# A change to a kernel

A Trainium2 kernel in Tile for eight cores. Each change is traced through the code before it is run; then its result is given, and at the end why.

## The inputs

From the reference program:

~~~python
kernel_name = 'mk_adj_resnorm_d2_adj_r2_ea862b'
~~~

The reference program's inputs, by name, type and shape, before any split over the cores:

~~~text
x: bfloat16 [4096, 256]
adj: bfloat16 [4096, 4096]
L0_gnn_W1: bfloat16 [256, 256]
L0_gnn_b1: bfloat16 [256]
L0_gnn_asrc1: bfloat16 [256]
L0_gnn_adst1: bfloat16 [256]
L0_gnn_W2: bfloat16 [256, 256]
L0_gnn_b2: bfloat16 [256]
L0_gnn_asrc2: bfloat16 [256]
L0_gnn_adst2: bfloat16 [256]
L1_gnn_wq0: bfloat16 [256, 256]
L1_gnn_bq0: bfloat16 [256]
L1_gnn_wk0: bfloat16 [256, 256]
L1_gnn_bk0: bfloat16 [256]
L1_gnn_wv0: bfloat16 [256, 256]
L1_gnn_bv0: bfloat16 [256]
L1_gnn_wres: bfloat16 [256, 256]
L1_gnn_bres: bfloat16 [256]
L1_gnn_wq1: bfloat16 [256, 256]
L1_gnn_bq1: bfloat16 [256]
L1_gnn_wk1: bfloat16 [256, 256]
L1_gnn_bk1: bfloat16 [256]
L1_gnn_wv1: bfloat16 [256, 256]
L1_gnn_bv1: bfloat16 [256]
~~~

## The kernel

This version passes the check below. Parts that the changes do not touch are left out, as marked.

~~~python
from contextlib import ExitStack
import concourse.bass as bass
import concourse.tile as tile
from concourse import mybir
BF = mybir.dt.bfloat16
F32 = mybir.dt.float32
ALU = mybir.AluOpType
ACTF = mybir.ActivationFunctionType
AX = mybir.AxisListType
GROUPS = [list(range(8))]
SAFE = 30.0
XW = 272
def input_shard_spec():
    return {"adj": (("core_a", "core_b", "hbm"), None)}
def kernel(tc, ins, outs):
    with ExitStack() as es:
        _body(tc, tc.nc, ins, outs[0], es)
def _weave(fg, bg, per):
    bg = iter(bg)
    for _ in fg:
        for _ in range(per):
            f = next(bg, None)
            if f is not None:
                f()
    for f in bg:
        f()
def _body(tc, nc, ins, out, es):
    V, S, G, T = nc.vector, nc.scalar, nc.gpsimd, nc.tensor
    keep = es.enter_context(tc.sbuf_pool(name="keep", bufs=1))
    work = es.enter_context(tc.sbuf_pool(name="work", bufs=2))
    ps_big = es.enter_context(tc.psum_pool(name="ps_big", bufs=2))
    ps_tp = es.enter_context(tc.psum_pool(name="ps_tp", bufs=2))
    ps_mi = es.enter_context(tc.psum_pool(name="ps_mi", bufs=2))
    def K(shape, dt, name):
        return keep.tile(shape, dt, name=name)
    def tp_tile():
        return ps_tp.tile([128, 1024], BF, name="tp")
    def mi_tile():
        return ps_mi.tile([128, 512], F32, name="mi")
    def big_tile():
        return ps_big.tile([128, 1024], F32, name="big")
    adjT = K([128, 4, 8, 512], BF, "adjT")
    h1a = [K([128, 8, XW], BF, f"h1a{r}") for r in range(4)]
    ident = K([128, 128], BF, "ident")
    ones = K([128, 128], BF, "ones")
    xown = K([128, 4, 256], BF, "xown")
# ... lines 47 to 53 stand in the diff
    pid = nc.sync.partition_id()
    G.memset(ident[:], 0.0)
    G.affine_select(out=ident[:], in_=ident[:], compare_op=ALU.not_equal, fill=1.0, base=0,
                    pattern=[[-1, 128]], channel_multiplier=1)
    G.memset(ones[:], 1.0)
    g_mask = ExitStack()
    gat = g_mask.enter_context(tc.sbuf_pool(name="gat", bufs=1))
    g_x = ExitStack()
    gx = g_x.enter_context(tc.sbuf_pool(name="gx", bufs=1))
    g_st = ExitStack()
    wst = es.enter_context(tc.sbuf_pool(name="wst", bufs=1, side="right"))
    early = g_st.enter_context(tc.sbuf_pool(name="early", bufs=1, side="right"))
    stage = g_st.enter_context(tc.sbuf_pool(name="stage", bufs=3, side="right"))
    defer1 = g_st.enter_context(tc.sbuf_pool(name="defer1", bufs=8, side="right"))
    mask = gat.tile([128, 4, 8, 512], BF, name="mask")
    h0a = [gx.tile([128, 8, XW], BF, name=f"h0a{r}") for r in range(4)]
# ... lines 70 to 80 stand in the diff
        nc.sync.dma_start(out=t[:], in_=ins[name][:].partition_broadcast(128))
        return t
    def load_wx(name):
        t = early.tile([128, 2, 258], BF, name="wx_" + name)
        nc.sync.dma_start(out=t[:, :, 0:256], in_=ins[name].rearrange("(c p) d -> p c d", p=128))
        return t
    def load_col(name):
        t = K([128, 2], BF, "c_" + name)
        nc.sync.dma_start(out=t[:], in_=ins[name].rearrange("(c p) -> p c", p=128), allow_slow_non_contiguous=True)
        return t
    nc.sync.dma_start(out=xown[:], in_=ins["x"][bass.ds(pid * 512, 512), :].rearrange("(r p) d -> p r d", p=128))
    W1 = load_wx("L0_gnn_W1")
    a1s, a1d, b1b = load_bc("L0_gnn_asrc1"), load_bc("L0_gnn_adst1"), load_bc("L0_gnn_b1")
    stages = []
    for R in range(8):
        st = stage.tile([128, 4, 512], BF, name="st")
        nc.sync.dma_start(out=st[:], in_=ins["adj"].rearrange("(r p) j -> p r j", p=128)[:, :, R * 512:(R + 1) * 512])
        stages.append(st)
        if R == 1:
            W2 = load_wx("L0_gnn_W2")
            a2s, a2d, b2b = load_bc("L0_gnn_asrc2"), load_bc("L0_gnn_adst2"), load_bc("L0_gnn_b2")
        if R == 0:
            adiag = early.tile([128, 4, 128], BF, name="adiag")
            for r in range(4):
                nc.sync.dma_start(out=adiag[:, r, :],
                                  in_=ins["adj"][r * 128:(r + 1) * 128, bass.ds(pid * 512 + r * 128, 128)])
    wq = [load_w(f"L1_gnn_wq{i}", wst) for i in range(2)]
    wk = [load_w(f"L1_gnn_wk{i}", wst) for i in range(2)]
# ... lines 109 to 116 stand in the diff
            for k, a in enumerate((a_s, a_d)):
                junk = work.tile([128, 256], F32, name="y4", bufs=4)
                V.scalar_tensor_tensor(out=junk[:], in0=Wm[:, c, 0:256], scalar=1.0, in1=a[:], op0=ALU.mult,
                                       op1=ALU.mult, accum_out=wc[:, c, k:k + 1])
        lo = K([128, 2, 2], BF, "wlo" + tag)
        V.tensor_copy(out=Wm[:, :, 256:258], in_=wc[:])
        V.tensor_tensor(out=lo[:], in0=wc[:], in1=Wm[:, :, 256:258], op=ALU.subtract)
        return lo
    def score_rows(Wm, lo, tag):
        wh = K([128, 2, 2], F32, "wh" + tag)
        wl = K([128, 2, 2], F32, "wl" + tag)
        V.tensor_copy(out=wh[:], in_=Wm[:, :, 256:258])
        V.tensor_copy(out=wl[:], in_=lo[:])
        rep = K([128, 2, 2, 128], BF, "wrep" + tag)
        for k in range(2):
            for c in range(2):
                S.activation(out=rep[:, k, c, :], in_=ones[:], func=ACTF.Copy, scale=(wh if k == 0 else wl)[:, c, 1:2])
        return rep
    def linear(Wm, lo, bb, xT, hs):
        ps = mi_tile()
        for c in range(2):
            T.matmul(ps[:, 0:258], xT[:, c, :], Wm[:, c, :], start=(c == 0), stop=False)
        for c in range(2):
            T.matmul(ps[:, 256:258], xT[:, c, :], lo[:, c, :], start=False, stop=(c == 1))
        V.tensor_tensor(out=hs[:, 0:256], in0=ps[:, 0:256], in1=bb[:], op=ALU.add)
        V.tensor_copy(out=scores_of(hs), in_=ps[:, 256:258])
    def scores_of(rows):
        return rows[..., 258:262].bitcast(F32)
    def tpose(src):
        tp = tp_tile()
        for c in range(2):
            T.transpose(tp[:, c * 128:(c + 1) * 128], src[:, c * 128:(c + 1) * 128], ident[:])
        return tp[:, 0:256].rearrange("p (c r) -> p c r", c=2)
    def ecopy(eng, out, in_):
        if eng is S:
            S.copy(out=out, in_=in_)
        else:
            eng.tensor_copy(out=out, in_=in_)
    def gather(cc, sem, dst, src):
        i32 = mybir.dt.int32
        inc = cc.remote_dma_broadcast_einops(dst.bitcast(i32), src.bitcast(i32), remote_sem=sem,
                                             repeat="R p f -> S p R f")
        cc.wait_inc(sem, inc, acquire=[dst])
    def flatT(t):
        return t.rearrange("p c i -> p (c i)")
    cc_stack = ExitStack()
    cc = cc_stack.enter_context(tc.collective(
        replica_groups=GROUPS, sems=8, shared_outs=[t[:] for t in h0a + h1a]))
    sems = list(cc.sems)
    def gat_g(xT4, rep, tag):
        ps = mi_tile()
        n = 0
        for c in range(2):
            for k in range(2):
                T.matmul(ps[:], rep[:, k, c, :], xT4[:, :, c, :], start=(n == 0), stop=(n == 3))
                n += 1
        Gt = gat.tile([128, 512], BF, name="G" + tag)
        S.activation(out=Gt[:], in_=ps[:], func=ACTF.Exp, scale=0.8)
        return Gt, ps
    def adj_block(b, eng=S):
        R, rr = b // 2, b % 2
        tp = tp_tile().rearrange("p (a i) -> p a i", a=2)
        for k in range(2):
            r = rr * 2 + k
            for rt in range(4):
                T.transpose(tp[:, k, rt * 128:(rt + 1) * 128], stages[R][:, rt, r * 128:(r + 1) * 128], ident[:])
        ecopy(eng, adjT[:, rr * 2:rr * 2 + 2, R, :], tp)
    def mask_block(b):
        R, rr = b // 2, b % 2
        V.tensor_scalar(out=mask[:, rr * 2:rr * 2 + 2, R, :], in0=adjT[:, rr * 2:rr * 2 + 2, R, :], scalar1=0.0,
                        scalar2=None, op0=ALU.not_equal)
    g_order = ExitStack()
    g_order.enter_context(tc.manual_schedule())
    G.memset(h0s[:, :, 256:XW], 1.0)
    xoT = early.tile([128, 4, 2, 128], BF, name="xoT")
# ... lines 192 to 207 stand in the diff
            junk = work.tile([128, 256], F32, name="y4", bufs=4)
            V.scalar_tensor_tensor(out=junk[:, 0:128], in0=adiag[:, r, :], scalar=1.0, in1=ident[:], op0=ALU.mult,
                                   op1=ALU.mult, accum_out=adj0[:, r:r + 1])
        V.tensor_scalar(out=adj0[:], in0=adj0[:], scalar1=0.0, scalar2=None, op0=ALU.is_equal)
    def gat_diag(sc, tag):
        ug = K([128, 3, 4], F32, "ug" + tag)
        S.activation(out=ug[:, 0, :], in_=sc[:, :, 0], func=ACTF.Exp)
        S.activation(out=ug[:, 1, :], in_=sc[:, :, 0], func=ACTF.Exp, scale=0.2)
        S.activation(out=ug[:, 2, :], in_=sc[:, :, 1], func=ACTF.Exp, scale=0.8)
        V.tensor_tensor(out=ug[:, 0, :], in0=ug[:, 0, :], in1=ug[:, 2, :], op=ALU.mult)
        V.tensor_tensor(out=ug[:, 0, :], in0=ug[:, 0, :], in1=ug[:, 1, :], op=ALU.max)
        V.tensor_tensor(out=ug[:, 0, :], in0=ug[:, 0, :], in1=adj0[:], op=ALU.mult)
        Dg = gat.tile([128, 4, 128], BF, name="Dg" + tag)
        for r in range(4):
            S.activation(out=Dg[:, r, :], in_=ident[:], func=ACTF.Copy, scale=ug[:, 0, r:r + 1])
        return Dg
    def key_factors(uv, gmx, ha, r):
        s = scores_of(ha[r])
        S.activation(out=uv[:, 0, r, :], in_=s[:, :, 0], func=ACTF.Exp)
        S.activation(out=uv[:, 1, r, :], in_=s[:, :, 0], func=ACTF.Exp, scale=0.2)
        S.mul(out=uv[:, 2, r, :], in_=s[:, :, 0], mul=0.8)
        S.mul(out=uv[:, 3, r, :], in_=s[:, :, 0], mul=0.2)
        V.tensor_reduce(out=gmx[:, r:r + 1], in_=s, axis=AX.XY, op=ALU.max, apply_absolute_value=True)
    def guard(maxes, tag):
        m = K([128, 1], F32, "gm" + tag)
        V.tensor_reduce(out=m[:], in_=maxes, axis=AX.X, op=ALU.max)
        ok = K([128, 1], BF, "gok" + tag)
        V.tensor_scalar(out=ok[:], in0=m[:], scalar1=SAFE, scalar2=None, op0=ALU.is_le)
# ... lines 236 to 243 stand in the diff
        nm = work.tile([128, 3, 4], F32, name="slow_m", bufs=1)
        V.tensor_copy(out=sd[:, 0, :], in_=sc[:, :, 1])
        V.tensor_scalar(out=sd[:, 1, :], in0=sc[:, :, 1], scalar1=0.2, scalar2=None, op0=ALU.mult)
        V.tensor_tensor(out=sd[:, 2, :], in0=sc[:, :, 0], in1=sc[:, :, 1], op=ALU.add)
        V.scalar_tensor_tensor(out=sd[:, 2, :], in0=sd[:, 2, :], scalar=0.2, in1=sd[:, 2, :], op0=ALU.mult, op1=ALU.max)
        V.tensor_scalar(out=nm[:, 0, :], in0=sd[:, 2, :], scalar1=-1.0, scalar2=None, op0=ALU.mult)
        def steps(use):
            with tc.For_i(0, 8) as R:
                bc = mi_tile()
                for r in range(4):
                    for q in range(2):
                        dg = work.tile([128, 128], BF, name="slow_d", bufs=2)
                        V.tensor_scalar(out=dg[:], in0=ident[:], scalar1=hl[q][:, r, bass.ds(R, 1)], scalar2=None,
                                        op0=ALU.mult)
                        T.matmul(bc[:, r * 128:(r + 1) * 128], ones[:], dg[:], start=(q == 0), stop=(q == 1))
                for rt in range(4):
                    S.activation(out=a[:], in_=bc[:], func=ACTF.Identity, bias=sd[:, 1, rt:rt + 1], scale=0.2)
                    V.scalar_tensor_tensor(out=a[:], in0=bc[:], scalar=sd[:, 0, rt:rt + 1], in1=a[:], op0=ALU.add,
                                           op1=ALU.max)
                    tp = tp_tile()
                    for r in range(4):
                        m = work.tile([128, 128], BF, name="slow_d", bufs=2)
                        V.tensor_copy(out=m[:], in_=mask[:, r, bass.ds(R, 1), rt * 128:(rt + 1) * 128]
                                      .rearrange("p a i -> p (a i)"))
                        T.transpose(tp[:, r * 128:(r + 1) * 128], m[:], ident[:])
                    pen = work.tile([128, 512], BF, name="E", bufs=6)
                    V.tensor_scalar(out=pen[:], in0=tp[:, 0:512], scalar1=-1.0, scalar2=1e30, op0=ALU.add, op1=ALU.mult)
                    V.tensor_tensor(out=a[:], in0=a[:], in1=pen[:], op=ALU.add)
                    use(R, rt)
        def row_max(R, rt):
            V.tensor_reduce(out=nm[:, 1, rt:rt + 1], in_=a[:], axis=AX.X, op=ALU.max, negate=True)
            V.tensor_tensor(out=nm[:, 0, rt:rt + 1], in0=nm[:, 0, rt:rt + 1], in1=nm[:, 1, rt:rt + 1], op=ALU.min)
        steps(row_max)
        V.tensor_tensor(out=nm[:, 2, :], in0=sd[:, 2, :], in1=nm[:, 0, :], op=ALU.add)
        S.activation(out=nm[:, 2, :], in_=nm[:, 2, :], func=ACTF.Exp)
        V.tensor_tensor(out=nm[:, 2, :], in0=nm[:, 2, :], in1=adj0[:], op=ALU.mult)
        for P in lateP:
            V.memset(P[:], 0.0)
        for rt in range(4):
            Zr = Z[rt // 2][:, rt % 2, 0:257]
# ... lines 284 to 288 left out
        def add_keys(R, rt):
            P = work.tile([128, 512], BF, name="E", bufs=6)
            S.activation(out=P[:], in_=a[:], func=ACTF.Exp, bias=nm[:, 0, rt:rt + 1], scale=1.0)
            tp = tp_tile()
            for r in range(4):
                T.transpose(tp[:, r * 128:(r + 1) * 128], P[:, r * 128:(r + 1) * 128], ident[:])
            PT = work.tile([128, 8, 128], BF, name="PT", bufs=3)
            V.tensor_copy(out=PT[:, 0:4, :], in_=tp[:, 0:512].rearrange("p (k i) -> p k i", k=4))
            for r in range(4):
                T.matmul(Z[rt // 2][:, rt % 2, 0:257], PT[:, r, :], x_of(r, R), start=False, stop=False)
        steps(add_keys)
        zero = work.tile([128, 128], BF, name="slow_d", bufs=2)
        V.memset(zero[:], 0.0)
        for rt in range(2 if lateP else 4):
            T.matmul(Z[rt // 2][:, rt % 2, 0:257], zero[:], x_own[:, rt, 0:257], start=False, stop=True)
    def edge_exp(Gt, sdb, uv, r, R, on_act):
        E = work.tile([128, 512], BF, name="E", bufs=6)
        col = [uv[:, k, r, R:R + 1] for k in range(4)]
        if on_act:
            t = work.tile([128, 512], F32, name="El", bufs=1)
            S.activation(out=t[:], in_=sdb[:], func=ACTF.Relu, bias=col[2], scale=0.8)
            S.activation(out=E[:], in_=t[:], func=ACTF.Exp, bias=col[3])
        else:
            V.tensor_scalar(out=E[:], in0=Gt[:], scalar1=col[0], scalar2=col[1], op0=ALU.mult, op1=ALU.max)
        return E
    def edge_mask(E, r, R, pool, on_pool):
        P = pool.tile([128, 512], BF, name="Pm")
        (G if on_pool else V).tensor_tensor(out=P[:], in0=E[:], in1=mask[:, r, R, :], op=ALU.mult)
        return P
    def edge_mm(Z, P, rts, x, first, last):
        for rt in rts:
            T.matmul(Z[rt // 2][:, rt % 2, 0:257], P[:, rt * 128:(rt + 1) * 128], x, start=first, stop=last)
    def z_tiles():
        return [big_tile().rearrange("p (a b) -> p a b", a=2) for _ in range(2)]
    def z_self(Z, Dg, xo):
        for r in range(4):
            T.matmul(Z[r // 2][:, r % 2, 0:257], Dg[:, r, :], xo[:, r, 0:257], start=False, stop=False)
    def gat_main(order, Z, Gt, sdb, uv, ha, pool, act_every, late_from, hooks):
# ... lines 327 to 341 stand in the diff
                f()
            if t < 32:
                r, R = order[t]
                Es[t] = edge_exp(Gt, sdb, uv, r, R, act_tile(t))
# ... lines 346 to 353 stand in the diff
        return late, lateP
    sc1, sc2 = scores_of(h0s), scores_of(h1s)
    uv1 = K([128, 4, 4, 8], F32, "uv1")
    gmx1 = K([128, 4], F32, "gmx1")
    Z = z_tiles()
    order1 = [(r, R) for r in range(4) for R in range(2)] + [(r, R) for R in range(2, 8) for r in range(4)]
# ... lines 360 to 378 stand in the diff
    def split_scores(src):
        hb = work.tile([128, 8], BF, name="slow_b", bufs=1)
        hl = [work.tile([128, 4, 8], F32, name=f"slow_h{q}", bufs=1) for q in range(2)]
        for r in range(4):
            V.tensor_copy(out=hb[:], in_=src(r))
            V.tensor_copy(out=hl[0][:, r, :], in_=hb[:])
            V.tensor_tensor(out=hl[1][:, r, :], in0=src(r), in1=hl[0][:, r, :], op=ALU.subtract)
        return hl
    with tc.If(bads["1"]):
        true_max_gat(Z, sc1, split_scores(lambda r: scores_of(h0a[r])[:, :, 0]), h0s,
# ... lines 389 to 425 stand in the diff
            A.append(At)
            for c in range(2):
                ps = mi_tile()
                for o in range(2):
                    T.matmul(ps[:, 0:256], wq[i][:, o, c * 128:(c + 1) * 128], wk[i][:, o, :], start=(o == 0),
                             stop=(o == 1))
                S.mul(out=At[:, c, :], in_=ps[:, 0:256], mul=1.0 / 16.0)
                yield
            q = K([128, 2], F32, f"qb{i}")
            qb.append(q)
            ps = mi_tile()
            for c in range(2):
                for o in range(2):
                    T.matmul(ps[:, c:c + 1], wk[i][:, o, c * 128:(c + 1) * 128], bqc[i][:, o:o + 1], start=(o == 0),
# ... lines 440 to 466 stand in the diff
    sems = list(cc.sems)
    g_d2 = ExitStack()
    defer2 = g_d2.enter_context(tc.sbuf_pool(name="defer2", bufs=19, reuse_waits="tile"))
    uv2 = K([128, 4, 4, 8], F32, "uv2")
    Z2 = z_tiles()
    gmx2 = K([128, 4], F32, "gmx2")
    steps = prep()
    hooks = {t: [] for t in range(40)}
    for r in range(4):
        hooks[8 * r].append(lambda r=r: key_factors(uv2, gmx2, h1a, r))
    Dg2 = []
    hooks[6].append(lambda: Dg2.append(gat_diag(sc2, "2")))
    hooks[12].append(lambda: z_self(Z2, Dg2[0], h1s))
# ... lines 480 to 486 stand in the diff
    with tc.If(bads["2"]):
        true_max_gat(Z2, sc2, split_scores(lambda r: scores_of(h1a[r])[:, :, 0]), h1s,
                     lambda r, R: h1a[r][:, bass.ds(R, 1), 0:257].rearrange("p a d -> p (a d)"), lateP2)
    def rstd(rs, mv, n):
        V.tensor_scalar(out=rs[:, 0, 0:n], in0=mv, scalar1=1e-5, scalar2=None, op0=ALU.add)
        G.tensor_tensor(out=rs[:, 1, 0:n], in0=rs[:, 0, 0:n], in1=epsc[:, 0:n], op=ALU.pow)
    def make_q(i, xTr, q):
        ps = mi_tile()
        for o in range(2):
            for c in range(2):
                T.matmul(ps[:, o * 128:(o + 1) * 128], A[i][:, c, o * 128:(o + 1) * 128], xTr[:, c, :],
# ... lines 498 to 563 stand in the diff
    def scores(i, rt, r):
        qT, xT, _ = LAYERS[i]
        if (i, rt) not in Ps:
            Ps[i, rt] = att.tile([128, 4, 1024], BF, name="P", bufs=4)
            stats[i, rt] = work.tile([128, 2, 4], F32, name="stat", bufs=4)
        P, st = Ps[i, rt], stats[i, rt]
        ps = big_tile()
        for h in range(2):
            for c in range(2):
                T.matmul(ps[:, h * 512:(h + 1) * 512], qT[:, rt, c, :], xT[r][:, h * 4:(h + 1) * 4, c, :],
                         start=(c == 0), stop=(c == 1))
# ... lines 575 to 585 stand in the diff
        V.reciprocal(out=nm[:, 6:7], in_=nm[:, 5:6])
# ... lines 587 to 593 stand in the diff
                                op1=ALU.mult)
    PTs = {}
    def turn(i, rt, r):
        tp = tp_tile()
        for R in range(8):
            T.transpose(tp[:, R * 128:(R + 1) * 128], Ps[i, rt][:, r, R * 128:(R + 1) * 128], ident[:])
        PT = work.tile([128, 8, 128], BF, name="PT", bufs=3)
        V.tensor_tensor(out=PT[:], in0=tp.rearrange("p (R i) -> p R i", R=8),
                        in1=adjT[:, r, :, rt * 128:(rt + 1) * 128], op=ALU.add)
        PTs[i, rt, r] = PT
    def mix(i, rt, r):
        xa = LAYERS[i][2]
        if r == 0:
# ... lines 607 to 694 stand in the diff
~~~

## The check

Each version is built for the chip and then run in the instruction-level simulator with its race detector on. The run must end, and the outputs must be finite and agree with the reference within bounds. A version can fail by a data race, a semaphore race, a deadlock, NaN or inf, wrong values, a read of memory that it has not written, or a refusal by the build. The simulator fills memory that was never written with NaN and refuses most reads of bytes that still belong to an earlier tile. Tile gives a tile its slot at its first write; tiles of one tag take their slots in the order in which the code first writes them, while other ready work may be reordered; a deadlock over slots is found when the kernel is built. The race detector takes semaphore waits and drains, with what follows from them, as order. Queue order serves between TensorE's matmuls and transposes, except in the row-tile case below; on another engine it does not order a compute instruction's write after an earlier compute instruction's read, whatever the distance. It also counts as data races, when nothing orders them, two engines on one PSUM bank and 32-partition quadrant, reads included; two matmuls from different row tiles of one tiling mode into one bank and quadrant; and two Pool instructions in which different Q7 cores both read or both write the same 16 partitions, the cores being counted from each operand's start partition. A wait on an engine's compute instruction covers its earlier compute instructions. Most reads of SBUF or PSUM bytes last written under another tensor's name are refused, padding included.

## Change 1, to the kernel above

~~~diff
--- before.py
+++ after.py
@@ -47,7 +47,6 @@
     h0s = K([128, 4, XW], BF, "h0s")
     x1f = K([128, 4, 256], F32, "x1f")
     h1s = K([128, 4, XW], BF, "h1s")
-    x1s = K([128, 4, XW], BF, "x1s")
     x1Ts = K([128, 4, 2, 128], BF, "x1Ts")
     epsc = K([128, 4], F32, "epsc")
     V.memset(epsc[:], -0.5)
@@ -70,11 +69,6 @@
     def load_w(name, pool=keep):
         t = pool.tile([128, 2, 256], BF, name="w_" + name)
         nc.sync.dma_start(out=t[:], in_=ins[name].rearrange("(c p) d -> p c d", p=128))
-        return t
-    def load_row(name):
-        t = K([128, 256], BF, "r_" + name)
-        G.memset(t[:], 0.0)
-        nc.sync.dma_start(out=t[0:1, :], in_=ins[name][:].unsqueeze(0))
         return t
     def load_bc(name):
         t = early.tile([128, 256], BF, name="bc_" + name)
@@ -109,8 +103,10 @@
     bqc = [load_col(f"L1_gnn_bq{i}") for i in range(2)]
     wv = [load_w(f"L1_gnn_wv{i}", wst) for i in range(2)]
     wres = load_w("L1_gnn_wres", wst)
-    bvr = [load_row(f"L1_gnn_bv{i}") for i in range(2)]
-    bresr = load_row("L1_gnn_bres")
+    brow = K([128, 3, 256], BF, "brow")
+    G.memset(brow[:], 0.0)
+    for k, name in enumerate(("L1_gnn_bv0", "L1_gnn_bres", "L1_gnn_bv1")):
+        nc.sync.dma_start(out=brow[0:1, k, :], in_=ins[name][:].unsqueeze(0))
     def score_vectors(Wm, a_s, a_d, tag):
         wc = K([128, 2, 2], F32, "wc" + tag)
         for c in range(2):
@@ -192,16 +188,14 @@
     for r in range(4):
         ecopy(S, xoT[:, r], tpose(xown[:, r, :]))
     lo1 = score_vectors(W1, a1s, a1d, "1")
-    adj_block(0)
+    rep1 = score_rows(W1, lo1, "1")
     for r in range(4):
         linear(W1, lo1, b1b, xoT[:, r], h0s[:, r, :])
         gather(cc, sems[r], h0a[r][:], h0s[:, r, :])
-    rep1 = score_rows(W1, lo1, "1")
     G1, _ = gat_g(xoT, rep1, "1")
-    for b in (1, 2):
+    for b in (0, 1, 2):
         adj_block(b)
-    for b in (0, 1, 2):
-        mask_block(b)
+    mask_block(0)
     adj0 = K([128, 4], F32, "adj0")
     def own_diagonal():
         for r in range(4):
@@ -236,8 +230,8 @@
         ps = mi_tile()
         T.matmul(ps[:, 0:1], ones[:], ok[:], start=True, stop=True)
         bad = K([128, 1], mybir.dt.int32, "gbad" + tag)
-        V.tensor_scalar(out=bad[:], in0=ps[:, 0:1], scalar1=127.5, scalar2=None, op0=ALU.is_lt)
-        return nc.values_load(bad[0:1, 0:1], min_val=0, max_val=1)
+        S.activation(out=bad[:], in_=ps[:, 0:1], func=ACTF.Copy, scale=-1.0, bias=128.0)
+        return bad
     def true_max_gat(Z, sc, hl, x_own, x_of, lateP):
         a = work.tile([128, 512], F32, name="El", bufs=1)
         sd = work.tile([128, 3, 4], F32, name="slow_s", bufs=1)
@@ -327,15 +321,17 @@
         late, lateP, Es, Ps = [], [], {}, {}
         def act_tile(n):
             return act_every and n % act_every == 2
+        def pool_tile(n):
+            return n < 29 and (act_tile(n) or n % 5 in ((0,) if act_every else (1, 3)))
         def mm(n):
             r, R = order[n]
             x, P = ha[r][:, R, 0:257], Ps.pop(n)
-            first, last = n == 0, n == mms[-1]
+            first, last = n == mms[0], n == mms[-1]
             edge_mm(Z, P, range(4) if n < late_from else (0, 1), x, first, last)
             if n >= late_from:
                 lateP.append(P)
                 late.append(lambda: edge_mm(Z, P, (2, 3), x, first, last))
-        mms = sorted(range(32), key=lambda n: n + (4.5 if act_tile(n) and n < 27 else 0))
+        mms = sorted(range(32), key=lambda n: n + (4.5 if act_tile(n) else 1.5 if pool_tile(n) else 0))
         todo = list(mms)
         for t in range(len(order) + 5):
             for f in hooks.get(t, ()):
@@ -346,8 +342,8 @@
             n = t - 1
             if 0 <= n < 32:
                 r, R = order[n]
-                Ps[n] = edge_mask(Es.pop(n), r, R, pool, act_tile(n) or n % 5 in (1, 3))
-            if t >= 4 and todo:
+                Ps[n] = edge_mask(Es.pop(n), r, R, pool, pool_tile(n))
+            if t >= 3 and todo and (t < 32 or todo[0] < 30):
                 mm(todo.pop(0))
         while todo:
             mm(todo.pop(0))
@@ -360,19 +356,24 @@
     bads = {}
     def set_bad(gmx, tag):
         bads[tag] = guard(gmx[:], tag)
+    def load_bad(tag):
+        bads[tag] = nc.values_load(bads[tag][0:1, 0:1], min_val=0, max_val=128)
     hooks = {t: [] for t in range(40)}
     for r in range(4):
         hooks[2 * r].append(lambda r=r: key_factors(uv1, gmx1, h0a, r))
     for b in range(3, 16):
         hooks[2 * b - 5].append(lambda b=b: adj_block(b))
         hooks[2 * b - 3].append(lambda b=b: mask_block(b))
+    hooks[1].insert(0, lambda: mask_block(2))
+    hooks[3].insert(0, lambda: mask_block(1))
     hooks[9].append(own_diagonal)
     Dg1, sv2 = [], []
     hooks[11].append(lambda: Dg1.append(gat_diag(sc1, "1")))
     hooks[16].append(lambda: z_self(Z, Dg1[0], h0s))
     hooks[18].append(lambda: set_bad(gmx1, "1"))
-    hooks[30].append(lambda: sv2.append(score_vectors(W2, a2s, a2d, "2")))
-    hooks[32].append(lambda: sv2.append(score_rows(W2, sv2[0], "2")))
+    hooks[30].append(lambda: load_bad("1"))
+    hooks[22].append(lambda: sv2.append(score_vectors(W2, a2s, a2d, "2")))
+    hooks[24].append(lambda: sv2.append(score_rows(W2, sv2[0], "2")))
     gat_main(order1, Z, G1, None, uv1, h0a, defer1, 0, 32, hooks)
     lo2, rep2 = sv2
     g_order.close()
@@ -389,37 +390,43 @@
                      lambda r, R: h0a[r][:, bass.ds(R, 1), 0:257].rearrange("p a d -> p (a d)"), [])
     h1T = K([128, 4, 2, 128], BF, "h1T")
     G.memset(h1s[:, :, 256:XW], 1.0)
-    def epilogue1(rts):
-        hs = []
-        for r in rts:
-            Zr = Z[r // 2][:, r % 2, :]
-            rl = work.tile([128, 1], F32, name="rl", bufs=4)
-            V.reciprocal(out=rl[:], in_=Zr[:, 256:257])
-            h = work.tile([128, 256], BF, name="Zn4", bufs=4)
-            S.activation(out=h[:], in_=Zr[:, 0:256], func=ACTF.Relu, scale=rl[:])
-            hs.append(h)
-        yield
-        for r, h in zip(rts, hs):
-            ecopy(V, h1T[:, r], tpose(h))
-        yield
-        for r in rts:
-            if r == 2:
-                G2s.extend(gat_g(h1T, rep2, "2"))
-                sdb2 = gat.tile([128, 512], F32, name="sdb2")
-                S.copy(out=sdb2[:], in_=G2s.pop())
-                G2s.append(sdb2)
+    def epilogue1():
+        rl = work.tile([128, 2, 2], F32, name="rl", bufs=2)
+        hs = [work.tile([128, 256], BF, name="Zn4", bufs=4) for _ in range(4)]
+        for b in range(2):
+            V.reciprocal(out=rl[:, b, :], in_=Z[b][:, :, 256])
+        def norm(r, eng):
+            Zr, q = Z[r // 2][:, r % 2, 0:256], rl[:, r // 2, r % 2:r % 2 + 1]
+            if eng is S:
+                S.activation(out=hs[r][:], in_=Zr, func=ACTF.Relu, scale=q)
+            else:
+                V.tensor_scalar(out=hs[r][:], in0=Zr, scalar1=q, scalar2=0.0, op0=ALU.mult, op1=ALU.max)
+        def send(r):
             linear(W2, lo2, b2b, h1T[:, r], h1s[:, r, :])
             gather(cc, sems[4 + r], h1a[r][:], h1s[:, r, :])
-            yield
-    A, qb, wvT, bvb = [], [], [], []
-    def transposed_w(w, name):
-        t = K([128, 2, 256], BF, name)
+        norm(0, S)
+        norm(2, V)
+        norm(1, S)
+        ecopy(V, h1T[:, 0], tpose(hs[0]))
+        norm(3, S)
+        ecopy(V, h1T[:, 2], tpose(hs[2]))
+        ecopy(V, h1T[:, 1], tpose(hs[1]))
+        send(0)
+        ecopy(V, h1T[:, 3], tpose(hs[3]))
+        G2, ps = gat_g(h1T, rep2, "2")
+        sdb2 = gat.tile([128, 512], F32, name="sdb2")
+        S.copy(out=sdb2[:], in_=ps[:])
+        for r in range(1, 4):
+            send(r)
+        return G2, sdb2
+    A, qb, bvb = [], [], []
+    wvT = [K([128, 2, 512], BF, "wvT0"), K([128, 2, 256], BF, "wvT1")]
+    def transposed_w(w, dst):
         tp = tp_tile()
         for ci in range(2):
             for co in range(2):
                 T.transpose(tp[:, (ci * 2 + co) * 128:(ci * 2 + co + 1) * 128], w[:, co, ci * 128:(ci + 1) * 128], ident[:])
-        S.copy(out=t[:], in_=tp[:, 0:512].rearrange("p (c o) -> p c o", c=2))
-        return t
+        S.copy(out=dst, in_=tp[:, 0:512].rearrange("p (c o) -> p c o", c=2))
     def prep():
         for i in range(2):
             At = K([128, 2, 256], BF, f"A{i}")
@@ -440,27 +447,25 @@
                              stop=(o == 1))
             S.mul(out=q[:], in_=ps[:, 0:2], mul=1.0 / 16.0)
             yield
-            b = K([128, 256], F32, f"bvb{i}")
+            n = 512 if i == 0 else 256
+            b = K([128, n], F32, f"bvb{i}")
             ps = mi_tile()
-            T.matmul(ps[:, 0:256], ones[:], bvr[i][:], start=True, stop=True)
-            S.copy(out=b[:], in_=ps[:, 0:256])
+            T.matmul(ps[:, 0:n], ones[:], brow[:].rearrange("p k d -> p (k d)")[:, i * 512:i * 512 + n], start=True, stop=True)
+            S.copy(out=b[:], in_=ps[:, 0:n])
             bvb.append(b)
             yield
-            wvT.append(transposed_w(wv[i], f"wvT{i}"))
+            transposed_w(wv[i], wvT[i][:, :, 0:256])
             yield
-        wvT.append(transposed_w(wres, "wresT"))
-        yield
-    G2s = []
+        transposed_w(wres, wvT[0][:, :, 256:512])
+        yield
     g_order = ExitStack()
     g_order.enter_context(tc.manual_schedule())
-    for _ in epilogue1(range(4)):
-        pass
-    G2, sdb2 = G2s
+    G2, sdb2 = epilogue1()
     cc_stack.close()
     g_st.close()
     g_x.close()
     x1p = es.enter_context(tc.sbuf_pool(name="x1p", bufs=1, side="right", reuse_waits="tile"))
-    x1a = [x1p.tile([128, 8, XW], BF, name=f"x1a{r}") for r in range(4)]
+    x1a = [x1p.tile([128, 8, 256], BF, name=f"x1a{r}") for r in range(4)]
     x1Ta = [x1p.tile([128, 8, 2, 128], BF, name=f"x1Ta{r}") for r in range(4)]
     cc = cc_stack.enter_context(tc.collective(
         replica_groups=GROUPS, sems=8, shared_outs=[t[:] for t in x1a + x1Ta]))
@@ -480,7 +485,8 @@
     for t in range(9, 25):
         hooks[t].append(lambda: next(steps, None))
     hooks[26].append(lambda: set_bad(gmx2, "2"))
-    late2, lateP2 = gat_main([(r, R) for r in range(4) for R in range(8)], Z2, G2, sdb2, uv2, h1a, defer2, 4, 16, hooks)
+    hooks[32].append(lambda: load_bad("2"))
+    late2, lateP2 = gat_main([(r, R) for r in range(4) for R in range(8)], Z2, G2, sdb2, uv2, h1a, defer2, 5, 16, hooks)
     for _ in steps:
         pass
     g_order.close()
@@ -498,66 +504,82 @@
                          start=(c == 0), stop=(c == 1))
             V.tensor_scalar(out=q[:, o, :], in0=ps[:, o * 128:(o + 1) * 128], scalar1=qb[i][:, o:o + 1],
                             scalar2=None, op0=ALU.add)
+    def mean_rstd(y, mv, k):
+        st = work.tile([128, 6], F32, name="bst", bufs=4)
+        V.bn_stats(out=st[:], in_=y)
+        V.bn_aggr(out=mv[:, k, :], in_=st[:])
+    g_order = ExitStack()
+    g_order.enter_context(tc.manual_schedule())
     qT0 = K([128, 4, 2, 128], BF, "qT0")
     res = K([128, 4, 256], F32, "res")
-    G.memset(x1s[:, :, 256:XW], 1.0)
-    def epilogue2(rts):
-        ys = []
+    v1s = h1s
+    x2Ts = x1Ts
+    def e2_rows(b):
+        rl = work.tile([128, 2, 2], F32, name="rl", bufs=2)
         mv = work.tile([128, 4, 2], F32, name="bmv")
-        for r in rts:
-            Zr = Z2[r // 2][:, r % 2, :]
-            rl = work.tile([128, 1], F32, name="rl", bufs=4)
-            V.reciprocal(out=rl[:], in_=Zr[:, 256:257])
-            y = work.tile([128, 256], F32, name="y4", bufs=4)
-            S.activation(out=y[:], in_=Zr[:, 0:256], func=ACTF.Relu, scale=rl[:])
-            ys.append(y)
-        yield
-        for r, y in zip(rts, ys):
-            V.tensor_tensor(out=y[:], in0=y[:], in1=xown[:, r, :], op=ALU.add)
-        for k, y in enumerate(ys):
-            st = work.tile([128, 6], F32, name="bst", bufs=4)
-            V.bn_stats(out=st[:], in_=y[:])
-            V.bn_aggr(out=mv[:, k, :], in_=st[:])
         rs = work.tile([128, 2, 4], F32, name="brs")
-        rstd(rs, mv[:, 0:len(rts), 1], len(rts))
-        yield
-        for k, r in enumerate(rts):
-            V.tensor_scalar(out=x1f[:, r, :], in0=ys[k][:], scalar1=mv[:, k, 0:1], scalar2=rs[:, 1, k:k + 1],
+        ys = [work.tile([128, 256], F32, name="y4", bufs=4) for _ in range(2)]
+        V.reciprocal(out=rl[:, 0, :], in_=Z2[b][:, :, 256])
+        S.activation(out=ys[0][:], in_=Z2[b][:, 0, 0:256], func=ACTF.Relu, scale=rl[:, 0, 0:1])
+        S.activation(out=ys[1][:], in_=Z2[b][:, 1, 0:256], func=ACTF.Relu, scale=rl[:, 0, 1:2])
+        yield
+        for k in range(2):
+            V.tensor_tensor(out=ys[k][:], in0=ys[k][:], in1=xown[:, b * 2 + k, :], op=ALU.add)
+            mean_rstd(ys[k][:], mv, k)
+        rstd(rs, mv[:, 0:2, 1], 2)
+        yield
+        xs = []
+        for k in range(2):
+            x = work.tile([128, 256], BF, name="Zn4", bufs=4)
+            V.tensor_scalar(out=x[:], in0=ys[k][:], scalar1=mv[:, k, 0:1], scalar2=rs[:, 1, k:k + 1], op0=ALU.subtract,
+                            op1=ALU.mult)
+            xs.append(x)
+        yield
+        for k in range(2):
+            r = b * 2 + k
+            ecopy(V, x1Ts[:, r], tpose(xs[k]))
+            gather(cc, sems[r], x1Ta[r].rearrange("p R c i -> p R (c i)"), flatT(x1Ts[:, r]))
+        for k in range(2):
+            V.tensor_scalar(out=x1f[:, b * 2 + k, :], in0=ys[k][:], scalar1=mv[:, k, 0:1], scalar2=rs[:, 1, k:k + 1],
                             op0=ALU.subtract, op1=ALU.mult)
-            S.copy(out=x1s[:, r, 0:256], in_=x1f[:, r, :])
-            yield
-        for r in rts:
-            ecopy(V, x1Ts[:, r], tpose(x1s[:, r, :]))
-            gather(cc, sems[r], x1Ta[r].rearrange("p R c i -> p R (c i)"), flatT(x1Ts[:, r]))
-            yield
-        for r in rts:
+        yield
+        for k in range(2):
+            r = b * 2 + k
             make_q(0, x1Ts[:, r], qT0[:, r])
             yield
-        for r in rts:
-            gather(cc, sems[4 + r], x1a[r][:], x1s[:, r, :])
+        for k in range(2):
+            r = b * 2 + k
             ps = mi_tile()
-            T.matmul(ps[:, 0:256], ones[:], bresr[:], start=True, stop=False)
             for c in range(2):
-                T.matmul(ps[:, 0:256], x1Ts[:, r, c, :], wvT[2][:, c, :], start=False, stop=(c == 1))
-            S.copy(out=res[:, r, :], in_=ps[:, 0:256])
+                T.matmul(ps[:], x1Ts[:, r, c, :], wvT[0][:, c, :], start=(c == 0), stop=(c == 1))
+            V.tensor_tensor(out=v1s[:, r, 0:256], in0=ps[:, 0:256], in1=bvb[0][:, 0:256], op=ALU.add)
+            V.tensor_tensor(out=res[:, r, :], in0=ps[:, 256:512], in1=bvb[0][:, 256:512], op=ALU.add)
+            gather(cc, sems[4 + r], x1a[r][:], v1s[:, r, 0:256])
             yield
-    _weave(epilogue2((0, 1)), late2, 1)
-    fin2 = epilogue2((2, 3))
-    for _ in fin2:
-        pass
+    e01, e23 = e2_rows(0), e2_rows(1)
+    def run(gen, n):
+        for _ in range(n):
+            next(gen, None)
+    run(e01, 3)
+    for f in late2:
+        f()
+    run(e23, 1)
+    run(e01, 1)
+    run(e23, 1)
+    run(e01, 2)
+    run(e23, 2)
+    run(e01, 2)
+    run(e23, 4)
     cc_stack.close()
     g_d2.close()
     g_mask.close()
     att = es.enter_context(tc.sbuf_pool(name="att", bufs=1, reuse_waits="tile"))
-    x2a = h1a
+    x2a = [t[:, :, 0:256] for t in h1a]
     x2Ta = [att.tile([128, 8, 2, 128], BF, name=f"x2Ta{r}") for r in range(4)]
-    x2s = att.tile([128, 4, XW], BF, name="x2s")
     x2f = att.tile([128, 4, 256], F32, name="x2f")
-    x2Ts = att.tile([128, 4, 2, 128], BF, name="x2Ts")
-    qT1, outs_s = h1T, xown
-    G.memset(x2s[:, :, 256:XW], 1.0)
+    qT1, outs_s, v2s = h1T, xown, h0s
     cc = cc_stack.enter_context(tc.collective(
-        replica_groups=GROUPS, sems=8, shared_outs=[t[:] for t in x2a + x2Ta]))
+        replica_groups=GROUPS, sems=8, shared_outs=[t[:] for t in h1a + x2Ta]))
     sems = list(cc.sems)
     LAYERS = ((qT0, x1Ta, x1a), (qT1, x2Ta, x2a))
     Ps, stats, Zps = {}, {}, {}
@@ -575,11 +597,14 @@
         V.tensor_reduce(out=st[:, 0, r:r + 1], in_=ps[:], axis=AX.X, op=ALU.max, negate=True)
         S.activation(out=P[:, r, :], in_=ps[:], func=ACTF.Exp, bias=st[:, 0, r:r + 1], scale=1.0,
                      accum_out=st[:, 1, r:r + 1])
-    def normalise(i, rt):
-        P, st = Ps[i, rt], stats[i, rt]
-        nm = work.tile([128, 8], F32, name="nm", bufs=4)
+    nms = {}
+    def row_max(i, rt):
+        st = stats[i, rt]
+        nm = nms[i, rt] = work.tile([128, 8], F32, name="nm", bufs=4)
         V.tensor_reduce(out=nm[:, 0:1], in_=st[:, 0, :], axis=AX.X, op=ALU.min)
         S.activation(out=nm[:, 1:5], in_=st[:, 0, :], func=ACTF.Exp, bias=nm[:, 0:1], scale=-1.0)
+    def normalise(i, rt):
+        P, st, nm = Ps[i, rt], stats[i, rt], nms[i, rt]
         junk = work.tile([128, 4], F32, name="junk4")
         V.scalar_tensor_tensor(out=junk[:], in0=nm[:, 1:5], scalar=1.0, in1=st[:, 1, :], op0=ALU.mult, op1=ALU.mult,
                                accum_out=nm[:, 5:6])
@@ -587,7 +612,7 @@
         f = work.tile([128, 4], F32, name="fac", bufs=4)
         V.tensor_scalar(out=f[:], in0=nm[:, 1:5], scalar1=nm[:, 6:7], scalar2=None, op0=ALU.mult)
         for r in range(4):
-            if r == 0:
+            if rt == 0 or r == 0:
                 V.tensor_scalar(out=P[:, r, :], in0=P[:, r, :], scalar1=f[:, r:r + 1], scalar2=None, op0=ALU.mult)
             else:
                 G.tensor_scalar(out=P[:, r, :], in0=P[:, r, :], scalar1=f[:, r:r + 1], scalar2=1.0, op0=ALU.mult,
@@ -607,88 +632,93 @@
             Zps[i, rt] = mi_tile()
         PT = PTs.pop((i, rt, r))
         for R in range(8):
-            T.matmul(Zps[i, rt][:, 0:257], PT[:, R, :], xa[r][:, R, 0:257], start=(r == 0 and R == 0),
+            T.matmul(Zps[i, rt][:, 0:256], PT[:, R, :], xa[r][:, R, 0:256], start=(r == 0 and R == 0),
                      stop=(r == 3 and R == 7))
-    def finish(i, rt):
-        Zp = Zps.pop((i, rt))
-        Zn = work.tile([128, 256], BF, name="Zn4", bufs=4)
-        S.copy(out=Zn[:], in_=Zp[:, 0:256])
-        cnt = work.tile([128, 1], F32, name="cnt")
-        V.tensor_copy(out=cnt[:], in_=Zp[:, 256:257])
-        yield
-        ZT = work.tile([128, 2, 128], BF, name="ZT4", bufs=4)
-        ecopy(S, ZT[:], tpose(Zn))
+    def finish0(rt):
+        Zp = Zps.pop((0, rt))
+        V.scalar_tensor_tensor(out=x2f[:, rt, :], in0=Zp[:, 0:256], scalar=0.0, in1=res[:, rt, :], op0=ALU.max,
+                               op1=ALU.add)
+        x = work.tile([128, 256], BF, name="Zn4", bufs=4)
+        S.copy(out=x[:], in_=x2f[:, rt, :])
+        yield
+        ecopy(V, x2Ts[:, rt], tpose(x))
+        gather(cc, sems[rt], x2Ta[rt].rearrange("p R c i -> p R (c i)"), flatT(x2Ts[:, rt]))
+        yield
+        make_q(1, x2Ts[:, rt], qT1[:, rt])
         yield
         ps = mi_tile()
         for c in range(2):
-            T.matmul(ps[:, 0:256], ZT[:, c, :], wvT[i][:, c, :], start=(c == 0), stop=(c == 1))
-        y = work.tile([128, 256], F32, name="y4", bufs=4)
-        V.scalar_tensor_tensor(out=y[:], in0=bvb[i][:], scalar=cnt[:], in1=ps[:, 0:256], op0=ALU.mult, op1=ALU.add)
-        if i == 0:
-            V.scalar_tensor_tensor(out=x2f[:, rt, :], in0=y[:], scalar=0.0, in1=res[:, rt, :], op0=ALU.max, op1=ALU.add)
-            S.copy(out=x2s[:, rt, 0:256], in_=x2f[:, rt, :])
-            yield
-            ecopy(S, x2Ts[:, rt], tpose(x2s[:, rt, :]))
-            gather(cc, sems[rt], x2Ta[rt].rearrange("p R c i -> p R (c i)"), flatT(x2Ts[:, rt]))
-            gather(cc, sems[4 + rt], x2a[rt][:], x2s[:, rt, :])
-            yield
-            make_q(1, x2Ts[:, rt], qT1[:, rt])
-            V.tensor_tensor(out=x2f[:, rt, :], in0=x2f[:, rt, :], in1=x1f[:, rt, :], op=ALU.add)
-            yield
-        else:
-            x3 = work.tile([128, 256], F32, name="y4", bufs=4)
-            V.scalar_tensor_tensor(out=x3[:], in0=y[:], scalar=0.0, in1=x2f[:, rt, :], op0=ALU.max, op1=ALU.add)
-            st = work.tile([128, 6], F32, name="bst", bufs=4)
-            mv = work.tile([128, 2], F32, name="bmv1")
-            V.bn_stats(out=st[:], in_=x3[:])
-            V.bn_aggr(out=mv[:], in_=st[:])
-            rs = work.tile([128, 2, 4], F32, name="brs")
-            rstd(rs, mv[:, 1:2], 1)
-            V.tensor_scalar(out=outs_s[:, rt, :], in0=x3[:], scalar1=mv[:, 0:1], scalar2=rs[:, 1, 0:1],
-                            op0=ALU.subtract, op1=ALU.mult)
-            yield
-            inc = cc.remote_dma_broadcast_einops(x1a[rt][:, :, 0:256], outs_s[:, rt, :], remote_sem=sems[rt],
-                                                 repeat="R p f -> S p R f")
-            cc.wait_inc(sems[rt], inc, acquire=[x1a[rt][:]])
-            nc.sync.dma_start(out=out.rearrange("(R r p) d -> r p R d", r=4, p=128)[rt], in_=x1a[rt][:, :, 0:256])
-            yield
-    for i in range(2):
-        if i == 1:
-            cc_stack.close()
-            cc = cc_stack.enter_context(tc.collective(
-                replica_groups=GROUPS, sems=4, shared_outs=[t[:] for t in x1a]))
-            sems = list(cc.sems)
-        if i == 0:
-            order = [(0, 0), (0, 1), (1, 0), (1, 1), (0, 2), (1, 2), (0, 3), (1, 3)]
-        else:
-            order = [(0, 0), (0, 1), (0, 2), (1, 0), (1, 1), (1, 2), (2, 0), (2, 1), (2, 2), (0, 3), (1, 3), (2, 3)]
-        order += [(rt, r) for rt in range(4) for r in range(4) if (rt, r) not in order]
-        done = 0
-        first = 8 if i == 0 else 10
-        def emit_s():
-            nonlocal done
-            if done < 16:
-                rt, r = order[done]
-                scores(i, rt, r)
-                done += 1
-                if all((rt, q) in order[:done] for q in range(4)):
-                    normalise(i, rt)
-        for _ in range(first):
-            emit_s()
-        fins = []
-        def step():
-            if fins and next(fins[0], 0) == 0:
-                fins.pop(0)
-        for u in range(17):
-            emit_s()
-            if u < 16:
-                turn(i, u // 4, u % 4)
+            T.matmul(ps[:, 0:256], x2Ts[:, rt, c, :], wvT[1][:, c, :], start=(c == 0), stop=(c == 1))
+        V.tensor_tensor(out=v2s[:, rt, 0:256], in0=ps[:, 0:256], in1=bvb[1][:], op=ALU.add)
+        gather(cc, sems[4 + rt], x2a[rt], v2s[:, rt, 0:256])
+        G.tensor_tensor(out=x2f[:, rt, :], in0=x2f[:, rt, :], in1=x1f[:, rt, :], op=ALU.add)
+        yield
+    def finish1(rt):
+        Zp = Zps.pop((1, rt))
+        x3 = work.tile([128, 256], F32, name="y4", bufs=4)
+        V.scalar_tensor_tensor(out=x3[:], in0=Zp[:, 0:256], scalar=0.0, in1=x2f[:, rt, :], op0=ALU.max, op1=ALU.add)
+        mv = work.tile([128, 4, 2], F32, name="bmv")
+        rs = work.tile([128, 2, 4], F32, name="brs")
+        mean_rstd(x3[:], mv, 0)
+        rstd(rs, mv[:, 0:1, 1], 1)
+        yield
+        V.tensor_scalar(out=outs_s[:, rt, :], in0=x3[:], scalar1=mv[:, 0, 0:1], scalar2=rs[:, 1, 0:1],
+                        op0=ALU.subtract, op1=ALU.mult)
+        gather(cc, sems[rt], x1a[rt][:], outs_s[:, rt, :])
+        nc.sync.dma_start(out=out.rearrange("(R r p) d -> r p R d", r=4, p=128)[rt], in_=x1a[rt][:])
+        yield
+    units = [[(0, 0), (1, 0), (0, 1), (1, 1), (0, 2), (0, 3), (1, 2), (1, 3)]
+             + [(rt, r) for rt in (2, 3) for r in range(4)],
+             [(0, 0), (0, 1), (1, 0), (1, 1), (2, 0), (2, 1), (0, 2), (1, 2), (2, 2), (3, 0), (0, 3), (3, 1), (1, 3),
+              (3, 2), (2, 3), (3, 3)]]
+    pend, seen, fins = [], [], []
+    def emit_s(i):
+        if not units[i]:
+            return
+        rt, r = units[i].pop(0)
+        scores(i, rt, r)
+        for f in pend:
+            f()
+        pend.clear()
+        seen.append((i, rt))
+        if seen.count((i, rt)) == 4:
+            row_max(i, rt)
+            pend.append(lambda: normalise(i, rt))
+    def step():
+        while fins and next(fins[0], 0) == 0:
+            fins.pop(0)
+    def slot(i, u, n):
+        for k in n:
+            emit_s(k)
+        if not n:
+            for f in pend:
+                f()
+            pend.clear()
+        if u < 16:
+            turn(i, u // 4, u % 4)
+            step()
+        if u > 0:
+            mix(i, (u - 1) // 4, (u - 1) % 4)
+            if u % 4 == 0:
+                fins.append((finish0, finish1)[i](u // 4 - 1))
                 step()
-            if u > 0:
-                mix(i, (u - 1) // 4, (u - 1) % 4)
-                if u % 4 == 0:
-                    fins.append(finish(i, u // 4 - 1))
-                step()
-        while fins:
-            step()
+    for _ in range(8):
+        emit_s(0)
+    ahead = {8: [1], 12: [1], 13: [1], 14: [1], 15: [1]}
+    for u in range(17):
+        slot(0, u, [0] if u < 8 else ahead.get(u, []))
+    for _ in range(8):
+        emit_s(1)
+        step()
+    while fins:
+        step()
     cc_stack.close()
+    cc = cc_stack.enter_context(tc.collective(
+        replica_groups=GROUPS, sems=4, shared_outs=[t[:] for t in x1a]))
+    sems = list(cc.sems)
+    for u in range(17):
+        slot(1, u, [1] if units[1] else [])
+    while fins:
+        step()
+    g_order.close()
+    cc_stack.close()
~~~

### Trace

1. Hunks in order.
- `x1s` and `load_row` go; `brow` [128,3,256] BF replaces three bias rows.
- `rep1` moves ahead of the gathers, `adj_block(0)` behind them; only `mask_block(0)` stays up front.
- `guard` computes `bad` on ScalarE as int32 and returns the tile; `load_bad` loads it later.
- `gat_main`: new `pool_tile`, `mms` keys, `first`, start at t=3.
- Hooks: masks 1 and 2, W2 score work at 22/24.
- `epilogue1` rewritten (tags "rl", "Zn4"); `wvT` is 512 and 256 wide, `bvb0` 512.
- `x1a` is 256 wide; second epilogue is `e2_rows`; `v1s=h1s`, `x2Ts=x1Ts`, `v2s=h0s`, `x2a` slices of `h1a`.
- Attention gathers projected values; the tail runs under manual schedule with `units`, `slot`, `ahead`.

2. Bias rows. `brow` is zeroed whole, then row 0 gets bv0, bres, bv1. For i=0 the slice is 0:512 (bv0|bres), for i=1 512:768 (bv1). Output [128,512] F32 is 2 KiB, one bank. All bytes are written before the matmul.

3. Guard. With all `ok`=1 the matmul gives 128, and `scale=-1.0, bias=128.0` gives 0, as before on healthy inputs. ScalarE reading PSUM and writing SBUF is legal. `load_bad("1")` at hook 30 follows `set_bad` at 18; "2" is 26 then 32; both precede their `tc.If`. How `tc.If` treats a value above 1 is not printed, but the expected value is 0.

4. Early masks. order1 opens (0,0),(0,1),(1,0),(1,1),(2,0),(2,1). Edge mask n runs at t=n+1 after hooks. n=1 needs block 2: hook 1, same t. n=4 needs block 1: hook 3, used at t=5. n=5 needs block 3: adj hook 1, mask hook 3, used at t=6. n=8 at t=9 needs block 4, masked at 5. Closed. Could moving `adj_block(0)` starve stage slots? Stage 0 is released only by blocks 0 and 1 together, and block 1 already stood after the gathers, which need W1 and xown, loaded before the stages.

5. `mms`, GAT 2 (act n%5==2, pool n%5==0). Keys: 0→1.5, 1→1, 2→6.5, 3, 4, 5→6.5, 6. Order begins 1,0,3,4,6,2,5,8. Pop k happens at t=k+3 and needs P[n], made at t=n+1, so n ≤ k+2. Tightest: n=6 at k=4, 6≤6. The pattern repeats by five. The end is 26,22,25,28,29,30,31,27: at t=31 k=28 is n=29, made at t=30; 30, 31, 27 follow the loop, because `todo[0] < 30` fails. GAT 1 begins 0,2,1,4: n=4 at k=3, 4≤5. Closed.

6. Start flag. Tile 1 goes first in GAT 2, so `n == mms[0]` is the right start; each rt owns one bank, and tile 1 covers all four. `z_self` at hook 12 comes after. Late tiles are n≥16, appended in matmul order, with 27 as last. defer2 has 19 slots: 16 late plus a few early ones while few late exist. Held.

7. `epilogue1`. `Z[b][:, :, 256]` is [128,2] into `rl[:, b, :]`. Each "Zn4" tile is written once, four slots. In the `norm` calls S reads banks rt 0, 1, 3 and V reads rt 2; Tile serializes same-bank pairs of two engines within a tensor. `gat_g` follows all four `h1T` copies. `mi` tiles are drained at once.

8. `e2_rows` has eight yields. e01 gets 3+1+2+2=8, e23 1+1+2+4=8, so every stage executes. Z2[0] is read before `late2`; is it complete? Late matmuls touch rts 2,3 only, which are Z2[1], so yes. e23 starts after them. "y4" holds 2+2 of four slots. `mv[:, 0:2, 1]` is filled before `rstd`.

9. Value path. v = x·wvT + bias, so (P+adj)·v carries bias times the row sum, as the former count column did. `res` takes columns 256:512 with bres. The matmul [128,512] fills one bank. `scalar_tensor_tensor` has one PSUM tensor input; the Trainium skill's PSUM page warns that a second is read as zeros, and here `res` is in SBUF. x2f is copied for x2 before x1f is added on Pool, and both Pool operands are in SBUF.

10. Reused sources. Does writing `v1s` hit h1s still being sent? The gathers, the GAT 2 reads and a collective close come earlier in code under the same tile name, and Tile tracks write-after-read on tile accesses. x1Ts and h0s are the same case. The internals of the remote send are not printed, so some doubt stays. Columns 256 and up are not read afterwards by layer code; `x2a` stops at 256, even in int32 units, row step 272.

11. Layer 0 loop. Eight emits: (0,3) completes rt 0, normalised after (1,2); (1,3) completes rt 1, normalised in u=0 after (2,0). rt 2 completes at u=3, flushed at u=4; rt 3 at u=7, flushed at u=8. Turns of rt 2 start at u=8, rt 3 at u=12.

12. `finish0(0)`: u=4 x2f, u=5 gather x2Ta[0], u=6 make_q, u=7 values. The ahead emit at u=8, (0,0), needs qT1[0] and x2Ta[0]: present. u=12 (0,1): x2Ta[1] gathered at u=9. u=13 (1,0): qT1[1] at u=10. u=15 (2,0): qT1[2] at u=14. The eight further emits are interleaved with `finish0(3)`: gather on the first step, make_q on the second; (3,0) is fifth, (0,3) sixth. Closed.

13. Slots. "P" has four: layer 1 rt 0 at u=8 takes rt 0's slot, last read by turn at u=3; rt 3 at the fifth further emit, after u=15. `mi` has two: at u=6 and u=7 Zps(0,1) holds one and the transients use the other; slots come from a free pool, so no rotation forces a cycle.

14. Layer 1. 5+8 emits leave three: (3,2),(2,3),(3,3) at u=0..2. rt 0 is normalised after (3,1), rt 1 in u=0, rt 2 in u=2, rt 3 at u=3 by the empty branch. x1a is reopened as shared output after mix(0,3,3), its last reader.

15. Weighing. Space shrinks overall (x1s, x2s and x2Ts removed, x1a narrowed; bvb0 adds 1 KiB). No fault was found. The riskiest new access is the rewrite of sent buffers (`v1s = h1s`, `x2Ts = x1Ts`), closed by Tile's tracking of the named tiles. Next comes a build surprise in the longer manual schedule. The forecast is a pass.

Verdict before the run: it passes the check (chance of passing: 72 in 100).

### Result

The version passed the check.

## Why change 1 passed

A near version read memory that it had not written, or went out of bounds:

~~~text
concourse.bass_interp.WorkerFailure: Worker process crashed during simulation: 2 (exit code 1), 4 (exit code 1), 5 (exit code 1), 6 (exit code 1), 7 (exit code 1)
Worker 2 raised RuntimeError: Attempt to read data for psum tensor big_1249 (id: 52) accessed memory that's potentially conflicting with
- big_335 (line 41, id: 13)
(The other workers' errors are in this exception's `r
~~~

From that version to this one:

~~~diff
--- before.py
+++ after.py
@@ -327,5 +327,5 @@
             r, R = order[n]
             x, P = ha[r][:, R, 0:257], Ps.pop(n)
-            first, last = n == 0, n == mms[-1]
+            first, last = n == mms[0], n == mms[-1]
             edge_mm(Z, P, range(4) if n < late_from else (0, 1), x, first, last)
             if n >= late_from:
~~~

The easiest place to break was the start flag of the second `gat_main` call, which now gets `act_every` 5. There `pool_tile(0)` is true, so the `mms` key gives tile 0 the value 1.5 and tile 1 the value 1. Tile 1's matmuls are therefore the first into the four banks of `Z2`. `first, last = n == mms[0], n == mms[-1]` sets `start` on tile 1.

The near version kept `first, last = n == 0, n == mms[-1]`, so tile 1 accumulated with `start=False` into banks just given to `Z2`. Its message is a read of `big_1249` meeting bytes of `big_335`. The message names no instruction; `big_1249` is likely a `Z2` tile and `big_335` an earlier owner, perhaps from the first layer.

In the first call `act_every` is 0, tile 0 keeps key 0, and both forms agree. The kernel before the change delayed only `act_tile` entries, so tile 0 led there too.

The message states no accumulation rule; that is on the Trainium skill's PSUM page: a matmul without `first_mm` adds where the bit is set, and a later `first_mm` discards the sum. On a chip (not run) the near version would lose tile 1's part without an error.

The trace in hindsight. The forecast was right. Step 6 decided it: "Tile 1 goes first in GAT 2, so `n == mms[0]` is the right start", with the order taken from step 5, which recounts correctly.

One slip, in step 4: "n=1 needs block 2: hook 1, same t". Edge mask 1 runs at t=2, one trip after hook 1; the order still holds.

Step 15 put the greatest risk in the sent buffers, while the near run broke at the start flag that step 6 had closed. Step 10 left the send's internals open, which the pass settles for the simulator only; step 13 leaned on free-pool slot allocation, which is settled when the kernel is built.

To carry over. When a change reorders the matmuls of an accumulation group by a sort key, work out which one is issued first under each set of arguments, and check that `start` sits on that one and not on index 0.
